# Final combine of the routed expert rows and the closing layernorm: slot-major part rows, earlier loads, and normalization split between ScalarE and VectorE

A Trainium2 kernel in raw Bass, reviewed for correctness before it was run.

## The reference

~~~python
import numpy as np
import jax
import jax.numpy as jnp
def _softmax(x, axis=-1):
    return jax.nn.softmax(x, axis=axis)
def _gelu(x):
    return jax.nn.gelu(x, approximate=True)
def _silu(x):
    return jax.nn.silu(x)
def _sigmoid(x):
    return jax.nn.sigmoid(x)
def _layernorm(x, axis=-1, eps=1e-05):
    m = jnp.mean(x, axis=axis, keepdims=True)
    v = jnp.var(x, axis=axis, keepdims=True)
    return (x - m) / jnp.sqrt(v + eps)
def _scatter_add(tgt, idx, src, axis=0):
    return tgt.at[idx].add(src)
def _segment_sum(src, seg, n):
    return jax.ops.segment_sum(src, seg, n)
kernel_name = 'mk_seq_postln_d1_jaxref_r8_3d1109'
def setup_inputs(seed: int=0):
    np.random.seed(seed)
    _w = jnp.asarray
    def _L0_attn_setup():
        import jax, jax.numpy as jnp
        import numpy as np
        NUM_HEADS = 16
        CHUNK = 64
        RMS_EPS = 1.1920928955078125e-07
        def _forward(x, w_in, w_out):
            B, S, D = x.shape
            H, hd, C = (NUM_HEADS, D // NUM_HEADS, CHUNK)
            proj = x @ w_in.T
            q, k, v, a, g = jnp.split(proj, 5, axis=-1)
            rs = lambda t: t.reshape(B, S, H, hd)
            q, k, v, a, g = map(rs, (q, k, v, a, g))
            q = q * jax.lax.rsqrt(jnp.mean(q * q, axis=-1, keepdims=True) + RMS_EPS)
            k = jnp.tanh(k)
            a = jnp.clip(jax.nn.sigmoid(a + 2.0), 0.6, 0.9995)
            u = k * v
            NC = S // C
            a_r = a.reshape(B, NC, C, H, hd).transpose(1, 0, 2, 3, 4)
            u_r = u.reshape(B, NC, C, H, hd).transpose(1, 0, 2, 3, 4)
            def step(state, au):
                a_c, u_c = au
                prefix = jnp.cumprod(a_c, axis=1)
                acc = jnp.cumsum(u_c / jnp.maximum(prefix, 1e-06), axis=1)
                states = prefix * (state[:, None] + acc)
                return (states[:, -1], states)
            state0 = jnp.zeros((B, H, hd), dtype=jnp.float32)
            _, mem = jax.lax.scan(step, state0, (a_r, u_r))
            memory = mem.transpose(1, 0, 2, 3, 4).reshape(B, S, H, hd)
            gate = jax.nn.sigmoid(g)
            y = gate * (q * memory) + (1.0 - gate) * v
            return y.reshape(B, S, D) @ w_out.T
        key = jax.random.key(seed)
        k1, k2, k3 = jax.random.split(key, 3)
        B, S, D = (2, 512, 256)
        x = jax.random.normal(k1, (B, S, D), dtype=jnp.float32)
        w_in = jax.random.normal(k2, (5 * D, D), dtype=jnp.float32) * 0.02
        w_out = jax.random.normal(k3, (D, D), dtype=jnp.float32) * 0.02
        return {'x': x, 'w_in': w_in, 'w_out': w_out}
    _L0_attn_in = _L0_attn_setup()
    def _L0_ffn_setup():
        import jax, jax.numpy as jnp
        import numpy as np
        B, S, H = (2, 64, 256)
        E, I, K = (64, 176, 6)
        NS = 2
        SH_I = I * NS
        key = jax.random.key(seed)
        ks = jax.random.split(key, 6)
        s = 0.02
        return {'hidden_states': jax.random.normal(ks[0], (B, S, H), jnp.float32), 'gate_w': jax.random.normal(ks[1], (E, H), jnp.float32) * s, 'experts_w1': jax.random.normal(ks[2], (E, I, H), jnp.float32) * s, 'experts_w2': jax.random.normal(ks[3], (E, H, I), jnp.float32) * s, 'shared_gate_up': jax.random.normal(ks[4], (2 * SH_I, H), jnp.float32) * s, 'shared_down': jax.random.normal(ks[5], (H, SH_I), jnp.float32) * s}
    _L0_ffn_in = _L0_ffn_setup()
    _d = {'L0_attn_x': _L0_attn_in['x'], 'L0_attn_w_in': _L0_attn_in['w_in'], 'L0_attn_w_out': _L0_attn_in['w_out'], 'L0_ffn_gate_w': _L0_ffn_in['gate_w'], 'L0_ffn_experts_w1': _L0_ffn_in['experts_w1'], 'L0_ffn_experts_w2': _L0_ffn_in['experts_w2'], 'L0_ffn_shared_gate_up': _L0_ffn_in['shared_gate_up'], 'L0_ffn_shared_down': _L0_ffn_in['shared_down']}
    _x0 = _d['L0_attn_x']
    _d['L0_attn_x'] = jax.random.normal(jax.random.fold_in(jax.random.key(seed), 1), (4, 256, 256), dtype=_x0.dtype)
    del _x0
    return _d
def reference(L0_attn_x, L0_attn_w_in, L0_attn_w_out, L0_ffn_gate_w, L0_ffn_experts_w1, L0_ffn_experts_w2, L0_ffn_shared_gate_up, L0_ffn_shared_down):
    def _L0_attn_ref(x, w_in, w_out):
        import jax, jax.numpy as jnp
        import numpy as np
        NUM_HEADS = 16
        CHUNK = 64
        RMS_EPS = 1.1920928955078125e-07
        def _forward(x, w_in, w_out):
            B, S, D = x.shape
            H, hd, C = (NUM_HEADS, D // NUM_HEADS, CHUNK)
            proj = x @ w_in.T
            q, k, v, a, g = jnp.split(proj, 5, axis=-1)
            rs = lambda t: t.reshape(B, S, H, hd)
            q, k, v, a, g = map(rs, (q, k, v, a, g))
            q = q * jax.lax.rsqrt(jnp.mean(q * q, axis=-1, keepdims=True) + RMS_EPS)
            k = jnp.tanh(k)
            a = jnp.clip(jax.nn.sigmoid(a + 2.0), 0.6, 0.9995)
            u = k * v
            NC = S // C
            a_r = a.reshape(B, NC, C, H, hd).transpose(1, 0, 2, 3, 4)
            u_r = u.reshape(B, NC, C, H, hd).transpose(1, 0, 2, 3, 4)
            def step(state, au):
                a_c, u_c = au
                prefix = jnp.cumprod(a_c, axis=1)
                acc = jnp.cumsum(u_c / jnp.maximum(prefix, 1e-06), axis=1)
                states = prefix * (state[:, None] + acc)
                return (states[:, -1], states)
            state0 = jnp.zeros((B, H, hd), dtype=jnp.float32)
            _, mem = jax.lax.scan(step, state0, (a_r, u_r))
            memory = mem.transpose(1, 0, 2, 3, 4).reshape(B, S, H, hd)
            gate = jax.nn.sigmoid(g)
            y = gate * (q * memory) + (1.0 - gate) * v
            return y.reshape(B, S, D) @ w_out.T
        return _forward(x, w_in, w_out)
    def _L0_ffn_ref(hidden_states, gate_w, experts_w1, experts_w2, shared_gate_up, shared_down):
        import jax, jax.numpy as jnp
        import numpy as np
        B, S, H = (2, 64, 256)
        E, I, K = (64, 176, 6)
        NS = 2
        SH_I = I * NS
        orig_shape = hidden_states.shape
        x = hidden_states.reshape(-1, orig_shape[-1])
        router_logits = x @ gate_w.T
        probs = jax.nn.softmax(router_logits, axis=-1)
        topk_w, topk_idx = jax.lax.top_k(probs, K)
        topk_w = topk_w / jnp.sum(topk_w, axis=-1, keepdims=True)
        combine = jnp.sum(jax.nn.one_hot(topk_idx, E, dtype=x.dtype) * topk_w[..., None], axis=1)
        h = jax.nn.silu(jnp.einsum('th,eih->tei', x, experts_w1))
        y = jnp.einsum('tei,ehi->teh', h, experts_w2)
        routed_out = jnp.einsum('teh,te->th', y, combine)
        gu = x @ shared_gate_up.T
        g, u = jnp.split(gu, 2, axis=-1)
        shared_out = jax.nn.silu(g) * u @ shared_down.T
        return (routed_out + shared_out).reshape(orig_shape)
    x = L0_attn_x
    x = _layernorm(x + _L0_attn_ref(x, L0_attn_w_in, L0_attn_w_out), axis=-1)
    x = _layernorm(x + _L0_ffn_ref(x, L0_ffn_gate_w, L0_ffn_experts_w1, L0_ffn_experts_w2, L0_ffn_shared_gate_up, L0_ffn_shared_down), axis=-1)
    return x
_drawn_inputs = setup_inputs
def setup_inputs(seed=0):
    import zlib
    import numpy as np
    out = dict(_drawn_inputs(seed))
    spreads = {}
    factors = {'L0_ffn_gate_w': 3.082,
     'L0_ffn_experts_w1': 2.815,
     'L0_ffn_experts_w2': 2.81,
     'L0_ffn_shared_gate_up': 2.845,
     'L0_ffn_shared_down': 2.843}
    for name, (base, spread) in spreads.items():
        noise = np.random.default_rng([zlib.crc32(name.encode()), seed]).standard_normal(out[name].shape)
        drawn = base * np.exp(spread * noise) if base else spread * noise
        out[name] = jnp.asarray(drawn.astype(out[name].dtype))
    for name, factor in factors.items():
        out[name] = (out[name] * factor).astype(out[name].dtype)
    return out
~~~

## The kernel before

This version passed the check below.

Parts that the change does not touch are left out, as marked.

~~~python
from contextlib import ExitStack
import concourse.bass as bass
from concourse import mybir
P = 128
F32 = mybir.dt.float32
BF16 = mybir.dt.bfloat16
U32 = mybir.dt.uint32
I32 = mybir.dt.int32
ALU = mybir.AluOpType
ACT = mybir.ActivationFunctionType
AX_X = mybir.AxisListType.X
B, S, D = 4, 256, 256
T = B * S
TT = T // P
TB = S // P
DC = D // P
HEADS, HD, CHUNK = 16, 16, 64
E, I, K = 64, 176, 6
IH = I // 2
SI = 2 * I
SM = [128, 128, 96]
RMS_EPS, LN_EPS = 1.1920928955078125e-07, 1e-5
W = DC * S
LANE = 2 * HEADS
PMIN, PMAX = 1e-6, 1e6
XC, XV, XI, XW = D, D + E, D + E + 8, D + E + 16
TOP = 2 * E * P
MISS = 8192.0
BIG = 3.0e38
U = 8
WU = 16
G = 4
LAG = 4
C_ID, C_TRI, C_ONE = 0, 128, 256
C_BASE = 384
C_OWN = C_BASE + E
C_IDS = C_OWN + E
C_HS = C_IDS + TT * 8
C_HX = C_HS + DC * LANE
C_TWO, C_EPS, C_RMS = C_HX + 2 * P, C_HX + 2 * P + 1, C_HX + 2 * P + 2
C_END = C_HX + 2 * P + 4
KQ, KK, KV, KA, KG = 0, 1, 2, 3, 4
BK, BV, BA, BG = 1, 2, 3, 4
QIN = (0, 6, 7, 4)
QOUT = (0, 6, 7, 0)
def build(nc, x_tok, x_t, w_in, w_out, gate, w1, w2, gu, down, const, out):
    rows_dram = nc.dram_tensor("slot_rows", [E * P, XW], F32).ap()
    part_dram = nc.dram_tensor("part_rows", [T * K, D], F32).ap()
    with ExitStack() as ctx:
        def sb(name, shape, dt=F32):
            return ctx.enter_context(nc.sbuf_tensor(name, shape, dt))
        def sem(name):
            return ctx.enter_context(nc.semaphore(name))
        bank = [ctx.enter_context(nc.psum_tensor(f"bank{i}", [P, 512], F32)) for i in range(8)]
        cst = sb("cst", [P, C_END])
        xtok = sb("xtok", [P, TT, D])
        xT = sb("xT", [P, B, DC, S])
        win = sb("win", [P, 5, DC, D])
        wout = sb("wout", [P, DC, D])
        gatew = sb("gatew", [P, DC, E])
# ... lines 61 to 63 left out
        ones = sb("ones", [P, P], BF16)
        shared_mem = sb("shared_mem", [P, 18 * W])
        (av0, av1, kk0, kk1, vv0, vv1, gg0, gg1, og0, og1, pref, wk, st, yT) = [
            shared_mem[:, i * W:(i + 1) * W] for i in range(14)]
        qn = [shared_mem[:, (14 + b) * W:(15 + b) * W] for b in range(B)]
        av, kk, vv, gg, og = (av0, av1), (kk0, kk1), (vv0, vv1), (gg0, gg1), (og0, og1)
        sq = (kk1, vv1, gg1, og1)
        xgT, hT, ysb = [shared_mem[:, i * U * D:(i + 1) * U * D].rearrange("p (u d) -> p u d", u=U)
                        for i in range(3)]
        heads = sb("heads", [P, W])
        msq = sb("msq", [P, S])
        rsq = sb("rsq", [P, S])
        res = sb("res", [P, TB, D])
        bst = sb("bst", [P, TB, 6])
        mv = sb("mv", [P, TB, 2])
        rstd = sb("rstd", [P, TB])
        x1 = sb("x1", [P, TT, XW])
        base = sb("base", [P, TT, D])
        x1T = sb("x1T", [P, DC, T])
        top = sb("top", [P, TB, 8])
        ntop = sb("ntop", [P, TB])
        left = sb("left", [P, TB, E])
        lg = sb("lg", [P, TB, E])
        mask = sb("mask", [P, TT, E], BF16)
        ex = sb("ex", [P, TB, E])
        den = sb("den", [P, TB])
        fits = sb("fits", [P, TT, E])
        place_v = sb("place_v", [P, TB, E])
        slot = sb("slot", [P, TT * K], U32)
        sg = [sb(f"sg{i}", [P, 512]) for i in range(2)]
        hsh = sb("hsh", [P, 3, T])
        w1r = sb("w1r", [P, WU, DC * I])
        w2r = sb("w2r", [P, WU, 2 * D])
        parts = w2r[:].rearrange("p u d -> p (u d)")[:, 0:4 * K * D].rearrange("p (n d) -> p n d", n=4)
        xg = sb("xg", [P, U, XW])
        same = sb("same", [P, G, 8])
        found = sb("found", [P, G])
        wts = sb("wts", [P, E])
        rid = sb("rid", [P, E], U32)
        fmv = sb("fmv", [P, TT, 2])
        fstd = sb("fstd", [P, TT])
        cnt = sb("cnt", [P, E])
        meta = sb("meta", [1, 1], I32)
        over_w = sb("over_w", [P, TT, E])
        over_z = sb("over_z", [P, TT * K], U32)
        over_f = sb("over_f", [P, TT, K])
        ident = cst[:, C_ID:C_ID + P]
        x_loaded = [sem(f"x_loaded{b}") for b in range(B)]
        k_loaded = [sem(f"k_loaded{i}") for i in range(5)]
        loaded = [sem(f"loaded{i}") for i in range(7)]
        LX, LWOUT, LGATE, LGU, LDN, LCST, LDN2 = range(7)
        warm = sem("warm")
        zero_ready = sem("zero_ready")
        rows_zeroed = sem("rows_zeroed")
        tri_ready = sem("tri_ready")
        q_ready = sem("q_ready")
        q_squared = sem("q_squared")
        q_copied = sem("q_copied")
        sumsq_ready = sem("sumsq_ready")
        msq_ready = sem("msq_ready")
        rsq_ready = sem("rsq_ready")
        qscale_ready = sem("qscale_ready")
        qn_ready = sem("qn_ready")
        proj_ready = sem("proj_ready")
        evac = sem("evac")
        kv_ready = sem("kv_ready")
# ... lines 130 to 151 left out
        sh_y_ready = sem("sh_y_ready")
        sh_y_used = sem("sh_y_used")
        cnt_ready = sem("cnt_ready")
        meta_ready = sem("meta_ready")
        w_ready = [sem(f"w_ready{u}") for u in range(WU)]
        xg_ready = [sem(f"xg_ready{u}") for u in range(U)]
        put = [sem(f"put{u}") for u in range(U)]
        found_ready = sem("found_ready")
        xt_ready = sem("xt_ready")
        xt_copied = sem("xt_copied")
        h_ready = sem("h_ready")
        silu_ready = sem("silu_ready")
        ymm_ready = sem("ymm_ready")
        y_copied = sem("y_copied")
        routed_done = sem("routed_done")
        over_zero = sem("over_zero")
        over_zidx = sem("over_zidx")
        over_loaded = sem("over_loaded")
        over_h = sem("over_h")
        over_silu = sem("over_silu")
        over_ymm = sem("over_ymm")
        over_added = sem("over_added")
        over_step = sem("over_step")
        sp_turn = sem("sp_turn")
        parts_loaded = [sem(f"parts_loaded{i}") for i in range(4)]
        parts_used = sem("parts_used")
        fvar_ready = sem("fvar_ready")
        fstd_ready = sem("fstd_ready")
        fin_ready = sem("fin_ready")
        out_stored = sem("out_stored")
        dstep = sem("dstep")
        block = ctx.enter_context(nc.Block())
        @block.sync
        def _(sp):
            for kind in (KQ, KA, KK, KV, KG):
                sp.dma_start(win[:, kind], w_in[kind].rearrange("p (c n) -> p c n", c=DC)).then_inc(k_loaded[kind], 16)
                if kind == KQ:
                    sp.dma_start(cst[:], const).then_inc(loaded[LCST], 16)
            sp.dma_start(wout[:], w_out.rearrange("(c p) n -> p c n", p=P)).then_inc(loaded[LWOUT], 16)
            sp.dma_start(xtok[:], x_tok.rearrange("(t p) d -> p t d", p=P)).then_inc(loaded[LX], 16)
            sp.dma_start(gatew[:], gate.rearrange("(c p) n -> p c n", p=P)).then_inc(loaded[LGATE], 16)
            sp.wait_ge(zero_ready, 1)
            sp.dma_start(rows_dram.rearrange("(p n u) w -> p n (u w)", p=P, u=U),
                         xg[:].rearrange("p u w -> p (u w)")[:, None, :].broadcast_to([P, E // U, U * XW])
                         ).then_inc(rows_zeroed, 16)
            sp.dma_start(guw[:], gu.rearrange("(c p) n -> p c n", p=P)).then_inc(loaded[LGU], 16)
            sp.dma_start(downw[:, 0:2, :], down[0:2 * P].rearrange("(c p) n -> p c n", p=P)).then_inc(loaded[LDN], 16)
            sp.dma_start(downw[0:SM[2], 2, :], down[2 * P:SI]).then_inc(loaded[LDN2], 16)
            def load_weights(e):
                sp.dma_start(w1r[:, e % WU, :], w1[e * P:(e + 1) * P, :]).then_inc(w_ready[e % WU], 16)
                sp.dma_start(w2r[0:IH, e % WU, :], w2[e * IH:(e + 1) * IH, :]).then_inc(w_ready[e % WU], 16)
            def load_rows(e):
                sp.dma_start(xg[:, e % U, :], rows_dram[e * P:(e + 1) * P, :]).then_inc(xg_ready[e % U], 16)
            for e in range(WU):
                load_weights(e)
            sp.wait_ge(scattered, 16 * TT * K)
            for e in range(U):
                load_rows(e)
            for e in range(U, E):
                sp.wait_ge(xt_ready, e - U + 1)
                sp.wait_ge(found_ready, (e - U) // G + 1)
                load_rows(e)
                if e + U < E:
                    sp.wait_ge(ymm_ready, e - U + 1)
                    load_weights(e + U)
            sp.wait_ge(meta_ready, 1)
            over = sp.value_load(meta[0:1, 0:1], min_val=0, max_val=1)
            with sp.If(over > 0):
                sp.wait_ge(ymm_ready, E)
                with sp.Fori(0, E) as n:
                    sp.dma_start(w1r[:, 0, :], w1[bass.ds(n * P, P), :]).then_inc(over_loaded, 16)
                    sp.dma_start(w2r[0:IH, 0, :], w2[bass.ds(n * IH, IH), :]).then_inc(over_loaded, 16)
                    sp.wait_ge(over_ymm, TT * n + TT)
                    sp.sem_inc(sp_turn, 1)
            sp.wait_ge(routed_done, 1)
            rows = part_dram.rearrange("(t p k) d -> t p (k d)", p=P, k=K)
            def load_parts(t):
                sp.dma_start(parts[:, t % 4, :], rows[t]).then_inc(parts_loaded[t % 4], 16)
            for t in range(4):
                load_parts(t)
            for t in range(4, TT):
                sp.wait_ge(parts_used, t - 3)
                load_parts(t)
            for t in range(TT):
                sp.wait_ge(fin_ready, t + 1)
                sp.dma_start(out[t * P:(t + 1) * P, :], base[:, t, :]).then_inc(out_stored, 16)
            sp.wait_ge(out_stored, 16 * TT)
        @block.gpsimd
        def _(pool):
            nc.gpsimd.memset(xg[:], 0.0).then_inc(zero_ready, 1)
            def gates(b):
                i = b % 2
                pool.wait_ge(evac, 5 * b + 3)
                nc.gpsimd.tensor_tensor(kk[i], kk[i], vv[i], ALU.mult).then_inc(kv_ready, 1)
                pool.wait_ge(evac, 5 * b + 4)
                pool.wait_ge(qn_ready, b + 1)
                nc.gpsimd.tensor_tensor(gg[i], gg[i], qn[b], ALU.mult).then_inc(gated_q_ready, 1)
                pool.wait_ge(evac, 5 * b + 5)
                nc.gpsimd.tensor_tensor(og[i], og[i], vv[i], ALU.mult).then_inc(gated_v_ready, 1)
            def spread(b, i):
                pool.wait_ge(slot_ready, b + 1)
                for n in range((b * TB + i) * K, (b * TB + i + 1) * K):
                    nc.gpsimd.indirect_dma_start(rows_dram, bass.IndirectOffsetOnAxis(ap=slot[:, n:n + 1], axis=0),
                                                 x1[:, n // K, :], None, bounds_check=E * P - 1, oob_is_err=False
                                                 ).then_inc(scattered, 16)
            for b in range(B - 1):
                gates(b)
            pool.wait_ge(rows_zeroed, 16)
            spread(0, 0)
# ... lines 261 to 265 left out
            def put_rows(e):
                pool.wait_ge(found_ready, e // G + 1)
                pool.wait_ge(y_copied, e + 1)
                nc.gpsimd.indirect_dma_start(part_dram, bass.IndirectOffsetOnAxis(ap=rid[:, e:e + 1], axis=0),
                                             ysb[:, e % U, :], None, bounds_check=T * K - 1, oob_is_err=False
                                             ).then_inc(put[e % U], 16)
            for e in range(E):
                put_rows(e)
            for u in range(U):
                pool.wait_ge(put[u], 16 * (E // U))
            pool.wait_ge(meta_ready, 1)
            over = pool.value_load(meta[0:1, 0:1], min_val=0, max_val=1)
            with pool.If(over > 0):
# ... lines 279 to 281 left out
                for n in range(TT * K):
                    nc.gpsimd.indirect_dma_start(part_dram, bass.IndirectOffsetOnAxis(ap=over_z[:, n:n + 1], axis=0),
                                                 ysb[:, 0, :], None, bounds_check=T * K - 1, oob_is_err=False
                                                 ).then_inc(over_step, 16)
                pool.wait_ge(over_step, 16 * TT * K)
                pool.wait_ge(over_added, E * (TT + 1))
            pool.sem_inc(routed_done, 1)
        @block.scalar
        def _(act):
            for b in range(B):
                act.dma_start(xT[:, b], x_t[b].rearrange("p (c t) -> p c t", c=DC)).then_inc(x_loaded[b], 16)
            act.wait_ge(warm, 1)
            nc.scalar.activation(fstd[:, 0:1], fstd[:, 1:2], ACT.Sqrt)
            for b in range(B):
                act.wait_ge(q_copied, b + 1)
                nc.scalar.activation(sq[b], qn[b], ACT.Square).then_inc(q_squared, 1)
            act.wait_ge(loaded[LCST], 16)
            act.wait_ge(sumsq_ready, B)
            nc.scalar.activation(msq[:], bank[5][:, 0:S], ACT.Sqrt, bias=cst[:, C_RMS:C_RMS + 1]).then_inc(msq_ready, 1)
            def keep(b):
                i = b % 2
                if b >= 2:
                    act.wait_ge(y_ready, b - 1)
                act.wait_ge(proj_ready, 4 * b + 1)
                nc.scalar.activation(av[i][:], bank[BA][:], ACT.Sigmoid, bias=cst[:, C_TWO:C_TWO + 1]).then_inc(evac, 1)
                act.wait_ge(proj_ready, 4 * b + 2)
                nc.scalar.activation(kk[i][:], bank[BK][:], ACT.Tanh).then_inc(evac, 1)
                act.wait_ge(proj_ready, 4 * b + 3)
                nc.scalar.activation(vv[i][:], bank[BV][:], ACT.Copy).then_inc(evac, 1)
                act.wait_ge(proj_ready, 4 * b + 4)
                nc.scalar.activation(gg[i][:], bank[BG][:], ACT.Sigmoid).then_inc(evac, 1)
                nc.scalar.activation(og[i][:], bank[BG][:], ACT.Sigmoid, scale=-1.0).then_inc(evac, 1)
            def root(b):
                act.wait_ge(var_ready, b + 1)
                if b > 0:
                    act.wait_ge(x1_ready, b)
                nc.scalar.activation(rstd[:], mv[:, :, 1], ACT.Sqrt, bias=cst[:, C_EPS:C_EPS + 1]).then_inc(rstd_ready, 1)
            def keep_x1t(b):
                act.wait_ge(x1t_ready, b + 1)
                nc.scalar.activation(x1T[:, :, b * S:(b + 1) * S],
                                     bank[6][:].rearrange("p (c t) -> p c t", c=DC), ACT.Copy).then_inc(x1t_copied, 1)
            def power(b):
                act.wait_ge(ntop_ready, b + 1)
                if b > 0:
                    act.wait_ge(slot_ready, b)
                for i in range(TB):
                    nc.scalar.activation(ex[:, i, :], lg[:, i, :], ACT.Exp,
                                         bias=ntop[:, i:i + 1]).then_inc(exp_ready, 1)
            def shared_gate(n):
                m = SM[n % 3]
                act.wait_ge(sh_gu_ready, 2 * n + 1)
                if n >= 2:
                    act.wait_ge(sh_h_ready, n - 1)
                nc.scalar.activation(sg[n % 2][0:m, :], bank[1 + n % 2][0:m, :], ACT.Silu).then_inc(sh_silu_ready, 1)
            keep(0)
# ... lines 337 to 353 left out
            def silu(e):
                act.wait_ge(h_ready, e + 1)
                if e >= U:
                    act.wait_ge(ymm_ready, e - U + 1)
                nc.scalar.activation(hT[0:IH, e % U, :], bank[2 + e % 4][0:IH, 0:2 * P], ACT.Silu).then_inc(silu_ready, 1)
            def weigh_y(e):
                act.wait_ge(found_ready, e // G + 1)
                if e >= U:
                    act.wait_ge(put[e % U], 16 * (e // U))
                act.wait_ge(ymm_ready, e + 1)
                nc.scalar.activation(ysb[:, e % U, :], bank[6 + e % 2][:, 0:D], ACT.Copy,
                                     scale=wts[:, e:e + 1]).then_inc(y_copied, 1)
            for s in range(1, E + 3):
                if s <= E:
                    silu(s - 1)
                if s >= 3:
                    weigh_y(s - 3)
            act.wait_ge(meta_ready, 1)
            over = act.value_load(meta[0:1, 0:1], min_val=0, max_val=1)
            with act.If(over > 0):
                with act.Fori(0, E) as n:
                    for t in range(TT):
                        act.wait_ge(over_h, TT * n + t + 1)
                        nc.scalar.activation(hT[0:IH, 0, :], bank[2][0:IH, 0:2 * P], ACT.Silu).then_inc(over_silu, 1)
            for t in range(TT):
                act.wait_ge(fvar_ready, t + 1)
                nc.scalar.activation(fstd[:, t:t + 1], fmv[:, t, 1:2], ACT.Sqrt,
                                     bias=cst[:, C_EPS:C_EPS + 1]).then_inc(fstd_ready, 1)
        @block.tensor
        def _(pe):
            mm, tp = nc.tensor.matmul, nc.tensor.transpose
            def project(out, kind, b):
                for c2 in range(DC):
                    for c in range(DC):
                        last = mm(out[:, c2 * S:(c2 + 1) * S], win[:, kind, c, c2 * P:(c2 + 1) * P],
                                  xT[:, b, c, :], start=(c == 0), stop=(c == DC - 1))
                return last
            def sum_squares(b):
                pe.wait_ge(q_squared, b + 1)
                for c in range(DC):
                    last = mm(bank[5][b * LANE:(b + 1) * LANE, 0:S],
                              cst[:, C_HS + c * LANE:C_HS + (c + 1) * LANE],
                              sq[b][:, c * S:(c + 1) * S], start=(c == 0), stop=(c == DC - 1))
                last.then_inc(sumsq_ready, 1)
            def spread_scale(b):
                r = slice(b * LANE, (b + 1) * LANE)
                for c in range(DC):
                    last = mm(bank[QOUT[b]][:, c * S:(c + 1) * S], cst[r, C_HX + c * P:C_HX + (c + 1) * P],
                              rsq[r, :], start=True, stop=True)
                last.then_inc(qscale_ready, 1)
            def kinds(b, which):
                for bk, kind, done in which:
                    if b == 0:
                        pe.wait_ge(k_loaded[kind], 16)
                    else:
                        pe.wait_ge(evac, 5 * (b - 1) + done)
                    project(bank[bk], kind, b).then_inc(proj_ready, 1)
            A_K_V = ((BA, KA, 1), (BK, KK, 2), (BV, KV, 3))
            GATE = ((BG, KG, 5),)
            def attend(b):
                pe.wait_ge(y_ready, b + 1)
                if b == 0:
                    pe.wait_ge(loaded[LWOUT], 16)
                    pe.wait_ge(qn_ready, B)
                else:
                    pe.wait_ge(attn_used, b)
                for i in range(TB):
# ... lines 421 to 433 left out
            def logits(b):
                pe.wait_ge(x1t_copied, b + 1)
                if b == 0:
                    pe.wait_ge(loaded[LGATE], 16)
                    pe.wait_ge(msq_ready, 1)
                else:
                    pe.wait_ge(logit_copied, b)
                for i in range(TB):
# ... lines 442 to 445 left out
            def ranks(b):
                pe.wait_ge(mask_ready, b + 1)
                if b == 0:
                    pe.wait_ge(tri_ready, 2)
                else:
                    pe.wait_ge(rank_used, b)
                for i in range(TB):
# ... lines 453 to 473 left out
            def shared_down(half):
# ... lines 475 to 479 left out
                for t in range(TT // 2 * half, TT // 2 * (half + 1)):
                    if t >= 2:
                        pe.wait_ge(sh_y_used, t - 1)
                    for n, m in enumerate(SM):
                        last = mm(bank[6 + t % 2][:, 0:D], hsh[0:m, n, t * P:(t + 1) * P], downw[0:m, n, :],
                                  start=(n == 0), stop=(n == 2))
                    last.then_inc(sh_y_ready, 1)
# ... lines 487 to 590 left out
        def _(dve):
            v = nc.vector
            steps = [0]
            def link(ins):
                steps[0] += 1
                ins.then_inc(dstep, 1)
                dve.wait_ge(dstep, steps[0])
            v.memset(fstd[:, 1:2], 1.0).then_inc(warm, 1)
            link(v.memset(heads[:], 0.0))
            link(v.memset(heads[:].rearrange("p (n s) -> p n s", s=CHUNK)[:, :, 0], 1.0))
# ... lines 601 to 608 left out
            def scale_q(b):
                dve.wait_ge(qscale_ready, b + 1)
                v.tensor_tensor(qn[b], qn[b], bank[QOUT[b]][:], ALU.mult).then_inc(qn_ready, 1)
            def prefix(b):
                a = av[b % 2]
                dve.wait_ge(evac, 5 * b + 1)
                link(v.tensor_scalar(a[:], a[:], 0.6, 0.9995, ALU.max, ALU.min))
                link(v.tensor_tensor_scan(pref, heads[:], a[:], 0.0, ALU.max, ALU.mult))
                link(v.memset(a[:, S:S + 1], 0.0))
            def recur(b):
                i = b % 2
                dve.wait_ge(kv_ready, b + 1)
                link(v.scalar_tensor_tensor(wk, pref, PMIN, kk[i], ALU.min, ALU.mult))
                link(v.tensor_tensor_scan(st, av[i][:], wk, 0.0, ALU.mult, ALU.add))
                dve.wait_ge(gated_q_ready, b + 1)
                link(v.scalar_tensor_tensor(wk, st, PMAX, gg[i], ALU.mult, ALU.mult))
                dve.wait_ge(gated_v_ready, b + 1)
                if b > 0:
                    dve.wait_ge(attn_ready, b)
                v.tensor_tensor(yT, wk, og[i], ALU.add).then_inc(y_ready, 1)
            def moments(b):
                dve.wait_ge(attn_ready, b + 1)
                if b == 0:
                    dve.wait_ge(loaded[LX], 16)
                v.tensor_tensor(res[:], bank[7][:].rearrange("p (t d) -> p t d", t=TB),
                                xtok[:, b * TB:(b + 1) * TB, :], ALU.add).then_inc(attn_used, 1)
                dve.wait_ge(attn_used, b + 1)
                for i in range(TB):
                    link(v.bn_stats(bst[:, i, :], res[:, i, :]))
                for i in range(TB):
                    ins = v.bn_aggr(mv[:, i, :], bst[:, i, :])
                ins.then_inc(var_ready, 1)
            def norm(b):
                dve.wait_ge(rstd_ready, b + 1)
                link(v.reciprocal(rstd[:], rstd[:]))
                for i in range(TB):
                    ins = v.tensor_scalar(x1[:, b * TB + i, 0:D], res[:, i, :], mv[:, i, 0:1], rstd[:, i:i + 1],
                                          ALU.subtract, ALU.mult)
                ins.then_inc(x1_ready, 1)
                dve.wait_ge(x1_ready, b + 1)
            def choose(b):
# ... lines 650 to 654 left out
                for i in range(TB):
                    link(v.max(left[:, i, 0:8], lg[:, i, :]))
                v.tensor_scalar(ntop[:], left[:, :, 0], -1.0, None, ALU.mult).then_inc(ntop_ready, 1)
                link(v.tensor_copy(top[:, :, 0:6], left[:, :, 0:6]))
                for i in range(TB):
                    link(v.match_replace(left[:, i, :], top[:, i, :], lg[:, i, :], -BIG))
                v.tensor_scalar(mask[:, b * TB:(b + 1) * TB, :], left[:], -0.5 * BIG, None, ALU.is_lt).then_inc(mask_ready, 1)
                dve.wait_ge(mask_ready, b + 1)
            def place(b):
# ... lines 664 to 666 left out
                for i in range(TB):
                    link(v.scalar_tensor_tensor(ex[:, i, :], ex[:, i, :], 1.0, mask[:, t0 + i, :], ALU.mult, ALU.mult,
                                                accum_out=den[:, i:i + 1]))
                link(v.reciprocal(den[:], den[:]))
                for i in range(TB):
                    link(v.tensor_scalar(x1[:, t0 + i, XC:XC + E], ex[:, i, :], den[:, i:i + 1], None, ALU.mult))
                dve.wait_ge(rank_ready, b + 1)
                rank = bank[0][:, 0:TB * E].rearrange("p (t e) -> p t e", t=TB)
                link(v.scalar_tensor_tensor(fits[:, t0:t1, :], rank, P - 0.5, m, ALU.is_lt, ALU.mult))
                v.tensor_tensor(place_v[:], cst[:, None, C_BASE:C_BASE + E].broadcast_to([P, TB, E]), rank,
                                ALU.subtract).then_inc(rank_used, 1)
                dve.wait_ge(rank_used, b + 1)
                link(v.tensor_tensor(place_v[:], place_v[:], fits[:, t0:t1, :], ALU.mult))
                for i in range(TB):
                    link(v.max(x1[:, t0 + i, XV:XV + 8], place_v[:, i, :]))
                v.tensor_scalar(slot[:, t0 * K:t1 * K].rearrange("p (t k) -> p t k", k=K), x1[:, t0:t1, XV:XV + K],
                                -1.0, float(TOP), ALU.mult, ALU.add).then_inc(slot_ready, 1)
            def shared_h(n):
                m, half = SM[n % 3], n // 3
                dve.wait_ge(sh_gu_ready, 2 * n + 2)
                dve.wait_ge(sh_silu_ready, n + 1)
                v.tensor_tensor(hsh[0:m, n % 3, half * (T // 2):(half + 1) * (T // 2)], sg[n % 2][0:m, :],
                                bank[3 + n % 2][0:m, :], ALU.mult).then_inc(sh_h_ready, 1)
            def add_shared(half):
                for t in range(TT // 2 * half, TT // 2 * (half + 1)):
                    dve.wait_ge(sh_y_ready, t + 1)
                    v.tensor_tensor(base[:, t, :], x1[:, t, 0:D], bank[6 + t % 2][:, 0:D], ALU.add).then_inc(sh_y_used, 1)
            dve.wait_ge(msq_ready, 1)
            v.reciprocal(rsq[:], msq[:]).then_inc(rsq_ready, 1)
            prefix(0)
            for b in range(B):
# ... lines 698 to 727 left out
            dve.wait_ge(cnt_ready, 1)
            link(v.tensor_scalar(cnt[:], bank[5][:, 0:E], P + 0.5, None, ALU.is_gt))
            link(v.tensor_reduce(found[:, 0:1], cnt[:], AX_X, ALU.max))
            v.tensor_copy(meta[:], found[0:1, 0:1]).then_inc(meta_ready, 1)
            dve.wait_ge(meta_ready, 1)
            def look(g):
# ... lines 734 to 736 left out
                own = cst[:, C_OWN + g * G:C_OWN + (g + 1) * G]
                link(v.tensor_tensor(same[:], xg[:, u:u + G, XV:XV + 8], own[:, :, None].broadcast_to([P, G, 8]),
                                     ALU.is_equal))
                link(v.tensor_tensor(same[:], same[:], xg[:, u:u + G, XI:XI + 8], ALU.mult))
                link(v.tensor_reduce(found[:], same[:], AX_X, ALU.add))
                for j in range(G):
                    e = g * G + j
                    v.tensor_copy(wts[:, e:e + 1], xg[:, u + j, XC + e:XC + e + 1])
                v.tensor_scalar(rid[:, g * G:(g + 1) * G], found[:], MISS, None, ALU.add).then_inc(found_ready, 1)
            def keep_x(e):
                if e >= U:
                    dve.wait_ge(h_ready, e - U + 1)
                dve.wait_ge(xt_ready, e + 1)
                v.tensor_copy(xgT[:, e % U, :], bank[e % 2][:, 0:D]).then_inc(xt_copied, 1)
            for e in range(E):
                keep_x(e)
                if e % G == 0:
                    look(e // G)
            over_n = dve.value_load(meta[0:1, 0:1], min_val=0, max_val=1)
            with dve.If(over_n > 0):
                v.tensor_scalar(over_w[:], fits[:], -1.0, 1.0, ALU.mult, ALU.add).then_inc(over_zidx, 1)
                v.tensor_scalar(over_f[:], x1[:, :, XV:XV + K], 0.5, -MISS, ALU.is_lt, ALU.mult).then_inc(over_zidx, 1)
                dve.wait_ge(over_zidx, 2)
                v.tensor_tensor(over_w[:], over_w[:], x1[:, :, XC:XC + E], ALU.mult).then_inc(over_zidx, 1)
                v.tensor_tensor(over_f[:], over_f[:], x1[:, :, XI:XI + K], ALU.add).then_inc(over_zidx, 1)
                dve.wait_ge(over_zidx, 4)
                v.tensor_scalar(over_z[:].rearrange("p (t k) -> p t k", k=K), over_f[:], 2 * MISS, None,
                                ALU.add).then_inc(over_zidx, 1)
                dve.wait_ge(over_zidx, 5)
                with dve.Fori(0, E) as n:
                    v.tensor_copy(found[:, 0:1], over_w[:, 0, bass.ds(n, 1)]).then_inc(over_added, 1)
                    for t in range(TT):
                        dve.wait_ge(over_ymm, TT * n + t + 1)
                        v.scalar_tensor_tensor(base[:, t, :], bank[6][:, 0:D], over_w[:, t, bass.ds(n, 1)], base[:, t, :],
                                               ALU.mult, ALU.add).then_inc(over_added, 1)
            def finish(t):
                dve.wait_ge(fstd_ready, t + 1)
                link(v.reciprocal(fstd[:, t:t + 1], fstd[:, t:t + 1]))
                v.tensor_scalar(base[:, t, :], base[:, t, :], fmv[:, t, 0:1], fstd[:, t:t + 1],
                                ALU.subtract, ALU.mult).then_inc(fin_ready, 1)
            H = K * D // 2
            for t in range(TT):
                dve.wait_ge(parts_loaded[t % 4], 16 * (t // 4 + 1))
                p = parts[:, t % 4, :]
                link(v.tensor_tensor(p[:, 0:H], p[:, 0:H], p[:, H:2 * H], ALU.add))
                link(v.tensor_tensor(p[:, 0:D], p[:, 0:D], p[:, D:2 * D], ALU.add))
                link(v.tensor_tensor(base[:, t, :], base[:, t, :], p[:, 2 * D:3 * D], ALU.add))
                v.tensor_tensor(base[:, t, :], base[:, t, :], p[:, 0:D], ALU.add).then_inc(parts_used, 1)
                dve.wait_ge(parts_used, t + 1)
                link(v.bn_stats(bst[:, 0, :], base[:, t, :]))
                v.bn_aggr(fmv[:, t, :], bst[:, 0, :]).then_inc(fvar_ready, 1)
                if t > 0:
                    finish(t - 1)
            finish(TT - 1)
def constants():
    import numpy as np
    c = np.zeros((P, C_END), np.float32)
    p = np.arange(P)
    c[:, C_ID:C_ID + P] = np.eye(P)
    c[:, C_TRI:C_TRI + P] = p[:, None] < p[None, :]
    c[:, C_ONE:C_ONE + P] = 1.0
    c[:, C_BASE:C_BASE + E] = TOP - P * np.arange(E)
    c[:, C_OWN:C_OWN + E] = TOP - P * np.arange(E) - p[:, None]
    ids = np.zeros((P, TT, 8))
    ids[:, :, 0:K] = (np.arange(TT)[None, :, None] * P + p[:, None, None]) * K + np.arange(K) - MISS
    c[:, C_IDS:C_IDS + TT * 8] = ids.reshape(P, TT * 8)
    c[:, C_TWO] = 2.0
    c[:, C_EPS] = LN_EPS
    c[:, C_RMS] = RMS_EPS
    for n in range(DC):
        head = n * (P // HD) + p // HD
        for half in range(2):
            c[p, C_HS + n * LANE + half * HEADS + head] = 1.0 / HD
        for b in range(B):
            c[b * LANE + head, C_HX + n * P + p] = 1.0
    return c
def kernel(**inputs):
    import numpy as np
    import concourse.bacc as bacc
    from concourse.bass_utils import run_bass_kernel_spmd
    nc = bacc.Bacc("TRN2", target_bir_lowering=False, num_devices=1)
    x = np.ascontiguousarray(inputs["L0_attn_x"]).reshape(T, D)
    w1 = np.asarray(inputs["L0_ffn_experts_w1"])
    w2 = np.asarray(inputs["L0_ffn_experts_w2"])
    arrays = {
        "x_tok": x,
        "x_t": x.reshape(B, S, DC, P).transpose(0, 3, 2, 1).reshape(B, P, DC * S),
        "w_in": np.asarray(inputs["L0_attn_w_in"]).reshape(5, D, DC, P).transpose(0, 3, 2, 1).reshape(5, P, DC * D),
        "w_out": np.asarray(inputs["L0_attn_w_out"]).T,
        "gate": np.asarray(inputs["L0_ffn_gate_w"]).T,
        "w1": w1.reshape(E, I, DC, P).transpose(0, 3, 2, 1).reshape(E * P, DC * I),
        "w2": w2.reshape(E, D, 2, IH).transpose(0, 3, 2, 1).reshape(E * IH, 2 * D),
        "gu": np.asarray(inputs["L0_ffn_shared_gate_up"]).T,
        "down": np.asarray(inputs["L0_ffn_shared_down"]).T,
        "const": constants(),
    }
    arrays = {k: np.ascontiguousarray(a) for k, a in arrays.items()}
    aps = [nc.dram_tensor(k, a.shape, F32, kind="ExternalInput").ap() for k, a in arrays.items()]
    out = nc.dram_tensor("out", [T, D], F32, kind="ExternalOutput").ap()
# ... lines 836 to 839 left out
~~~

## The change

The tail is reorganized so that expert results are stored slot-major in `part_rows`. Each whole slot plane of `[P, TT * D]` except the last is then loaded in one DMA and added to `base` in one wide VectorE instruction. A token's slots are sorted by ascending expert, so slot `k` is complete once expert `E - K + k` has been stored; the loads therefore start before the last experts finish, into buffers that are dead by then. The closing layernorm works on pairs of tiles, with ScalarE applying scale and shift to most tiles and VectorE finishing the last one, so that the two engines overlap with the output stores.

~~~diff
--- before.py
+++ after.py
@@ -93,16 +93,21 @@
         sg = [sb(f"sg{i}", [P, 512]) for i in range(2)]
         hsh = sb("hsh", [P, 3, T])
         w1r = sb("w1r", [P, WU, DC * I])
         w2r = sb("w2r", [P, WU, 2 * D])
-        parts = w2r[:].rearrange("p u d -> p (u d)")[:, 0:4 * K * D].rearrange("p (n d) -> p n d", n=4)
+        TD = TT * D
+        parts = [xtok[:].rearrange("p t d -> p (t d)"), xT[:].rearrange("p b c s -> p (b c s)"),
+                 win[:].rearrange("p k c n -> p (k c n)")[:, 0:TD], hsh[:].rearrange("p n t -> p (n t)")[:, 0:TD],
+                 shared_mem[:, 3 * U * D:3 * U * D + TD]]
+        parts.append(parts[0])
         xg = sb("xg", [P, U, XW])
         same = sb("same", [P, G, 8])
         found = sb("found", [P, G])
         wts = sb("wts", [P, E])
         rid = sb("rid", [P, E], U32)
         fmv = sb("fmv", [P, TT, 2])
         fstd = sb("fstd", [P, TT])
+        fshift = sb("fshift", [P, TT])
         cnt = sb("cnt", [P, E])
         meta = sb("meta", [1, 1], I32)
         over_w = sb("over_w", [P, TT, E])
         over_z = sb("over_z", [P, TT * K], U32)
@@ -172,13 +177,14 @@
         over_ymm = sem("over_ymm")
         over_added = sem("over_added")
         over_step = sem("over_step")
         sp_turn = sem("sp_turn")
-        parts_loaded = [sem(f"parts_loaded{i}") for i in range(4)]
+        parts_loaded = [sem(f"parts_loaded{i}") for i in range(7)]
         parts_used = sem("parts_used")
         fvar_ready = sem("fvar_ready")
         fstd_ready = sem("fstd_ready")
-        fin_ready = sem("fin_ready")
+        scale_ready = sem("scale_ready")
+        fin_ready = [sem(f"fin_ready{i}") for i in range(2)]
         out_stored = sem("out_stored")
         dstep = sem("dstep")
         block = ctx.enter_context(nc.Block())
         @block.sync
@@ -222,19 +228,24 @@
                     sp.dma_start(w1r[:, 0, :], w1[bass.ds(n * P, P), :]).then_inc(over_loaded, 16)
                     sp.dma_start(w2r[0:IH, 0, :], w2[bass.ds(n * IH, IH), :]).then_inc(over_loaded, 16)
                     sp.wait_ge(over_ymm, TT * n + TT)
                     sp.sem_inc(sp_turn, 1)
-            sp.wait_ge(routed_done, 1)
-            rows = part_dram.rearrange("(t p k) d -> t p (k d)", p=P, k=K)
-            def load_parts(t):
-                sp.dma_start(parts[:, t % 4, :], rows[t]).then_inc(parts_loaded[t % 4], 16)
-            for t in range(4):
-                load_parts(t)
-            for t in range(4, TT):
-                sp.wait_ge(parts_used, t - 3)
-                load_parts(t)
+                sp.wait_ge(routed_done, 1)
+            rows = part_dram.rearrange("(k p t) d -> k p (t d)", k=K, p=P)
+            for k in range(K):
+                if k == 0:
+                    for e in range(E - K - U + 1, E - K + 1):
+                        sp.wait_ge(put[e % U], 16 * (e // U + 1))
+                else:
+                    sp.wait_ge(put[(E - K + k) % U], 16 * ((E - K + k) // U + 1))
+                if k == K - 1:
+                    sp.wait_ge(parts_used, 1)
+                for h in range(2 if k == K - 1 else 1):
+                    n = TD // 2 if k == K - 1 else TD
+                    sp.dma_start(parts[k][:, h * n:(h + 1) * n], rows[k][:, h * n:(h + 1) * n]
+                                 ).then_inc(parts_loaded[k + h], 16)
             for t in range(TT):
-                sp.wait_ge(fin_ready, t + 1)
+                sp.wait_ge(fin_ready[t % 2], t // 2 + 1)
                 sp.dma_start(out[t * P:(t + 1) * P, :], base[:, t, :]).then_inc(out_stored, 16)
             sp.wait_ge(out_stored, 16 * TT)
         @block.gpsimd
         def _(pool):
@@ -374,12 +385,22 @@
                 with act.Fori(0, E) as n:
                     for t in range(TT):
                         act.wait_ge(over_h, TT * n + t + 1)
                         nc.scalar.activation(hT[0:IH, 0, :], bank[2][0:IH, 0:2 * P], ACT.Silu).then_inc(over_silu, 1)
-            for t in range(TT):
-                act.wait_ge(fvar_ready, t + 1)
-                nc.scalar.activation(fstd[:, t:t + 1], fmv[:, t, 1:2], ACT.Sqrt,
+            def root_f(g):
+                act.wait_ge(fvar_ready, g + 1)
+                nc.scalar.activation(fstd[:, g * TB:(g + 1) * TB], fmv[:, g * TB:(g + 1) * TB, 1], ACT.Sqrt,
                                      bias=cst[:, C_EPS:C_EPS + 1]).then_inc(fstd_ready, 1)
+            def scale_f(t):
+                act.wait_ge(scale_ready, t // TB + 1)
+                nc.scalar.activation(base[:, t, :], base[:, t, :], ACT.Identity, bias=fshift[:, t:t + 1],
+                                     scale=fstd[:, t:t + 1]).then_inc(fin_ready[t % 2], 1)
+            for g in range(TT // TB):
+                root_f(g)
+                if g > 0:
+                    scale_f(TB * g - 2)
+                    scale_f(TB * g - 1)
+            scale_f(TT - 2)
         @block.tensor
         def _(pe):
             mm, tp = nc.tensor.matmul, nc.tensor.transpose
             def project(out, kind, b):
@@ -768,27 +789,37 @@
                     for t in range(TT):
                         dve.wait_ge(over_ymm, TT * n + t + 1)
                         v.scalar_tensor_tensor(base[:, t, :], bank[6][:, 0:D], over_w[:, t, bass.ds(n, 1)], base[:, t, :],
                                                ALU.mult, ALU.add).then_inc(over_added, 1)
-            def finish(t):
-                dve.wait_ge(fstd_ready, t + 1)
-                link(v.reciprocal(fstd[:, t:t + 1], fstd[:, t:t + 1]))
-                v.tensor_scalar(base[:, t, :], base[:, t, :], fmv[:, t, 0:1], fstd[:, t:t + 1],
-                                ALU.subtract, ALU.mult).then_inc(fin_ready, 1)
-            H = K * D // 2
-            for t in range(TT):
-                dve.wait_ge(parts_loaded[t % 4], 16 * (t // 4 + 1))
-                p = parts[:, t % 4, :]
-                link(v.tensor_tensor(p[:, 0:H], p[:, 0:H], p[:, H:2 * H], ALU.add))
-                link(v.tensor_tensor(p[:, 0:D], p[:, 0:D], p[:, D:2 * D], ALU.add))
-                link(v.tensor_tensor(base[:, t, :], base[:, t, :], p[:, 2 * D:3 * D], ALU.add))
-                v.tensor_tensor(base[:, t, :], base[:, t, :], p[:, 0:D], ALU.add).then_inc(parts_used, 1)
-                dve.wait_ge(parts_used, t + 1)
-                link(v.bn_stats(bst[:, 0, :], base[:, t, :]))
-                v.bn_aggr(fmv[:, t, :], bst[:, 0, :]).then_inc(fvar_ready, 1)
-                if t > 0:
-                    finish(t - 1)
-            finish(TT - 1)
+            flat = base[:].rearrange("p t d -> p (t d)")
+            for k in range(K - 1):
+                dve.wait_ge(parts_loaded[k], 16)
+                v.tensor_tensor(flat, flat, parts[k], ALU.add).then_inc(parts_used, 1)
+                dve.wait_ge(parts_used, k + 1)
+            def last_add(g):
+                dve.wait_ge(parts_loaded[K - 1 + g // 2], 16)
+                c = slice(g * TB * D, (g + 1) * TB * D)
+                link(v.tensor_tensor(flat[:, c], flat[:, c], parts[K - 1][:, c], ALU.add))
+                for i in range(TB):
+                    link(v.bn_stats(bst[:, i, :], base[:, g * TB + i, :]))
+                for i in range(TB):
+                    ins = v.bn_aggr(fmv[:, g * TB + i, :], bst[:, i, :])
+                ins.then_inc(fvar_ready, 1)
+            def scale(g):
+                r = fstd[:, g * TB:(g + 1) * TB]
+                dve.wait_ge(fstd_ready, g + 1)
+                link(v.reciprocal(r, r))
+                v.scalar_tensor_tensor(fshift[:, g * TB:(g + 1) * TB], fmv[:, g * TB:(g + 1) * TB, 0], -1.0, r,
+                                       ALU.mult, ALU.mult).then_inc(scale_ready, 1)
+            for g in range(TT // TB):
+                last_add(g)
+                if g > 0:
+                    scale(g - 1)
+            scale(TT // TB - 1)
+            dve.wait_ge(scale_ready, TT // TB)
+            t = TT - 1
+            v.tensor_scalar(base[:, t, :], base[:, t, :], fmv[:, t, 0:1], fstd[:, t:t + 1],
+                            ALU.subtract, ALU.mult).then_inc(fin_ready[t % 2], 1)
 def constants():
     import numpy as np
     c = np.zeros((P, C_END), np.float32)
     p = np.arange(P)
@@ -797,9 +828,9 @@
     c[:, C_ONE:C_ONE + P] = 1.0
     c[:, C_BASE:C_BASE + E] = TOP - P * np.arange(E)
     c[:, C_OWN:C_OWN + E] = TOP - P * np.arange(E) - p[:, None]
     ids = np.zeros((P, TT, 8))
-    ids[:, :, 0:K] = (np.arange(TT)[None, :, None] * P + p[:, None, None]) * K + np.arange(K) - MISS
+    ids[:, :, 0:K] = np.arange(K) * T + p[:, None, None] * TT + np.arange(TT)[None, :, None] - MISS
     c[:, C_IDS:C_IDS + TT * 8] = ids.reshape(P, TT * 8)
     c[:, C_TWO] = 2.0
     c[:, C_EPS] = LN_EPS
     c[:, C_RMS] = RMS_EPS
~~~

## The check

The check is the build for the chip, then a run in the instruction-level simulator with its race detector on. The run must end, and the outputs must be finite and agree with the reference within bounds. The ways it can end:

A. it passes
B. a data race: two accesses to the same memory (SBUF, PSUM or DRAM) that nothing orders, a PSUM bank conflict among them
C. a semaphore race: a wait that different increments can meet, or an increment or clear that is not ordered with a wait and can change what the wait sees
D. deadlock or hang: instructions wait on each other for ever, whether the build finds the cycle, the simulator stops, or the run times out
E. NaN or inf turns up in an output or on the way
F. wrong values: finite, but they differ from the reference by more than the check allows
G. a read of memory that was never written or still holds another tile's data, or an access out of bounds
H. the build refuses the kernel: no space, an operand or instruction that the hardware rules do not allow, or a check of the builder such as low-precision accumulation
I. the chip stops the program with an error

## The review, before the run

**Row numbering.** The new ids are `np.arange(K) * T + p * TT + t - MISS`, and the read view is `"(k p t) d -> k p (t d)"`. Both name row k·1024 + 8p + t, at most 6143, and match the layout of `base`. `MISS` still sends absent rows out of bounds.

**Early loads.** `place_v` is TOP − 128e − rank, and `v.max` sorts it in descending order, so slot k holds the k-th smallest expert, at most 58 + k.
- For k = 0 the waits cover e = 51..58, one per `put` semaphore. Later planes add e = 59..63.
- Store e + 8 cannot start before store e lands, because `weigh_y` waits on `put`. The counts are therefore unambiguous.
- With overflow the sorting argument breaks, but `sp.wait_ge(routed_done, 1)` sits inside the `If` and covers that case.
- A detector that charged each indirect store with the whole of `part_dram` would object to these loads. By actual rows they are disjoint, and the earlier version already had unordered indirect stores to one tensor.

**Reused buffers.** `xtok`, `xT` and the 2048-column slices of `win` and `hsh` all fit.
- `shared_mem[:, 6144:8192]` covers `st`, `yT`, `qn[0]` and `qn[1]`, and lies clear of `xgT`, `hT` and `ysb`.
- Their last readers finish before the expert phase, and the `found_ready`, `y_copied` and `put` chain orders them before the loads.
- `parts[5]` is `xtok` again, guarded by `sp.wait_ge(parts_used, 1)`.

**Loads against adds.** `parts_loaded` has seven semaphores, each raised once by 16. Groups 0–1 wait on index 5 and groups 2–3 on index 6, which matches the 1024-column halves.

**Statistics.** `fvar_ready`, `fstd_ready` and `scale_ready` each count to 4 and have one producer each. VectorE runs add(0), add(1), scale(0), add(2), scale(1), add(3), scale(2), scale(3). ScalarE runs root 0, root 1, tiles 0–1, root 2, tiles 2–3, root 3, tiles 4–5, tile 6. No cycle appears. The shift is −mean·rstd, so the numerics are sound. Identity is cheap filler in every table set.

**Output semaphores, the place of least trust.** SP waits `sp.wait_ge(fin_ready[t % 2], t // 2 + 1)`.
- `fin_ready[0]` is raised only by ScalarE, for tiles 0, 2, 4 and 6. That is safe.
- `fin_ready[1]` is raised by ScalarE for tiles 1, 3 and 5, and by VectorE for tile 7 through the closing `v.tensor_scalar(...).then_inc(fin_ready[t % 2], 1)`.

The wait for tile 5 is ≥ 3 and is meant for `scale_f(5)`. Before tile 7, VectorE waits for its own `scale_ready` and, inside `scale(3)`, for `fstd_ready` ≥ 4, its last wait on ScalarE. That last increment comes from `root_f(3)`. On ScalarE `root_f(3)` follows `scale_f(3)` but precedes `scale_f(4)` and `scale_f(5)`.

VectorE's increment is thus ordered after tiles 1 and 3 and unordered with tile 5. Either increment can take `fin_ready[1]` from 2 to 3.

The bad order is also the likely one. After `root_f(3)` ScalarE has two activations of 256 columns to run, each with two pointer operands. By the Trainium skill's page "ScalarE: Activation LUTs" each costs roughly 370 ns plus 213 ns, less some overlap. VectorE has two tiny operations and one 256-column `tensor_scalar`.

SP can pass tile 4's wait, find `fin_ready[1]` already at 3, and store `base[:, 5, :]` while `scale_f(5)` is still rewriting it. A data race and possibly an unnormalized tile follow from that, but the ambiguous wait comes first. A separate semaphore for tile 7, or a VectorE wait on ScalarE's tile 5, would close it.

**Space.** `fshift` adds 32 bytes per partition and five semaphores are added; neither is close to a limit.

Chances: A 6%, B 16%, C 71%, D 1%, E 1%, F 3%, G 1%, H 1%, I 0%.

Forecast: C.

## The result

The version failed with a semaphore race.

~~~text
SemaphoreRace: SP (I-494) waits for semaphore $218 fin_ready1 >= 3, which can be met by Activation (I-1789) (incremented it to 3) and also by DVE (I-4161) (incremented it to 4): on hardware the wait may pass after either.
~~~

## The repair

A later version passed the same check. Against the failing version:

~~~diff
--- before.py
+++ after.py
@@ -177,19 +177,20 @@
         over_ymm = sem("over_ymm")
         over_added = sem("over_added")
         over_step = sem("over_step")
         sp_turn = sem("sp_turn")
         parts_loaded = [sem(f"parts_loaded{i}") for i in range(7)]
         parts_used = sem("parts_used")
         fvar_ready = sem("fvar_ready")
         fstd_ready = sem("fstd_ready")
         scale_ready = sem("scale_ready")
-        fin_ready = [sem(f"fin_ready{i}") for i in range(2)]
+        fin_ready = sem("fin_ready")
+        fin_last = sem("fin_last")
         out_stored = sem("out_stored")
         dstep = sem("dstep")
         block = ctx.enter_context(nc.Block())
         @block.sync
         def _(sp):
             for kind in (KQ, KA, KK, KV, KG):
                 sp.dma_start(win[:, kind], w_in[kind].rearrange("p (c n) -> p c n", c=DC)).then_inc(k_loaded[kind], 16)
                 if kind == KQ:
                     sp.dma_start(cst[:], const).then_inc(loaded[LCST], 16)
@@ -238,19 +239,22 @@
                 else:
                     sp.wait_ge(put[(E - K + k) % U], 16 * ((E - K + k) // U + 1))
                 if k == K - 1:
                     sp.wait_ge(parts_used, 1)
                 for h in range(2 if k == K - 1 else 1):
                     n = TD // 2 if k == K - 1 else TD
                     sp.dma_start(parts[k][:, h * n:(h + 1) * n], rows[k][:, h * n:(h + 1) * n]
                                  ).then_inc(parts_loaded[k + h], 16)
             for t in range(TT):
-                sp.wait_ge(fin_ready[t % 2], t // 2 + 1)
+                if t < TT - 1:
+                    sp.wait_ge(fin_ready, t + 1)
+                else:
+                    sp.wait_ge(fin_last, 1)
                 sp.dma_start(out[t * P:(t + 1) * P, :], base[:, t, :]).then_inc(out_stored, 16)
             sp.wait_ge(out_stored, 16 * TT)
         @block.gpsimd
         def _(pool):
             nc.gpsimd.memset(xg[:], 0.0).then_inc(zero_ready, 1)
             def gates(b):
                 i = b % 2
                 pool.wait_ge(evac, 5 * b + 3)
                 nc.gpsimd.tensor_tensor(kk[i], kk[i], vv[i], ALU.mult).then_inc(kv_ready, 1)
@@ -387,19 +391,19 @@
                         act.wait_ge(over_h, TT * n + t + 1)
                         nc.scalar.activation(hT[0:IH, 0, :], bank[2][0:IH, 0:2 * P], ACT.Silu).then_inc(over_silu, 1)
             def root_f(g):
                 act.wait_ge(fvar_ready, g + 1)
                 nc.scalar.activation(fstd[:, g * TB:(g + 1) * TB], fmv[:, g * TB:(g + 1) * TB, 1], ACT.Sqrt,
                                      bias=cst[:, C_EPS:C_EPS + 1]).then_inc(fstd_ready, 1)
             def scale_f(t):
                 act.wait_ge(scale_ready, t // TB + 1)
                 nc.scalar.activation(base[:, t, :], base[:, t, :], ACT.Identity, bias=fshift[:, t:t + 1],
-                                     scale=fstd[:, t:t + 1]).then_inc(fin_ready[t % 2], 1)
+                                     scale=fstd[:, t:t + 1]).then_inc(fin_ready, 1)
             for g in range(TT // TB):
                 root_f(g)
                 if g > 0:
                     scale_f(TB * g - 2)
                     scale_f(TB * g - 1)
             scale_f(TT - 2)
         @block.tensor
         def _(pe):
             mm, tp = nc.tensor.matmul, nc.tensor.transpose
@@ -812,19 +816,19 @@
                                        ALU.mult, ALU.mult).then_inc(scale_ready, 1)
             for g in range(TT // TB):
                 last_add(g)
                 if g > 0:
                     scale(g - 1)
             scale(TT // TB - 1)
             dve.wait_ge(scale_ready, TT // TB)
             t = TT - 1
             v.tensor_scalar(base[:, t, :], base[:, t, :], fmv[:, t, 0:1], fstd[:, t:t + 1],
-                            ALU.subtract, ALU.mult).then_inc(fin_ready[t % 2], 1)
+                            ALU.subtract, ALU.mult).then_inc(fin_last, 1)
 def constants():
     import numpy as np
     c = np.zeros((P, C_END), np.float32)
     p = np.arange(P)
     c[:, C_ID:C_ID + P] = np.eye(P)
     c[:, C_TRI:C_TRI + P] = p[:, None] < p[None, :]
     c[:, C_ONE:C_ONE + P] = 1.0
     c[:, C_BASE:C_BASE + E] = TOP - P * np.arange(E)
     c[:, C_OWN:C_OWN + E] = TOP - P * np.arange(E) - p[:, None]
~~~

## Why

**The fault.** SP stores the finished tiles in order and takes two semaphores by parity: `sp.wait_ge(fin_ready[t % 2], t // 2 + 1)`. The work is not divided by parity. ScalarE finishes tiles 0 to 6 through `scale_f`, and VectorE finishes tile 7 with a closing `v.tensor_scalar`. Both end in `.then_inc(fin_ready[t % 2], 1)`.

Counted out, `fin_ready[0]` gets tiles 0, 2, 4 and 6, all from ScalarE. `fin_ready[1]` gets tiles 1, 3 and 5 from ScalarE and tile 7 from VectorE. SP's wait for tile 5 is `fin_ready[1]` ≥ 5 // 2 + 1 = 3, which is the wait in the message.

**What orders the two producers.** Before tile 7, VectorE waits for `fstd_ready` ≥ 4 in `scale(3)` and then for its own `scale_ready` ≥ 4. The fourth `fstd_ready` comes from `root_f(3)`. ScalarE's program order is root 0, root 1, tiles 0 and 1, root 2, tiles 2 and 3, root 3, tiles 4 and 5, tile 6.

VectorE's increment therefore comes after those of tiles 1 and 3. Nothing orders it against tile 5. From a value of 2, either engine can supply the third count.

**How the message arises.** The only VectorE increment of this semaphore is tile 7, so that is I-4161. ScalarE took the value to 3 with its third increment, so I-1789 is `scale_f(5)`. In the simulated run ScalarE came first (to 3) and VectorE second (to 4). The checker objects because the order could have been the other way.

The other waits on `fin_ready[1]` hold by the same count. Values 1 and 2 can only come from tiles 1 and 3. Value 4 needs all four increments, so it is met only when tiles 1, 3, 5 and 7 have all finished.

**The repair.** `fin_ready` becomes one semaphore that only `scale_f` raises. ScalarE works through tiles 0 to 6 in order, so `sp.wait_ge(fin_ready, t + 1)` for t < 7 means that tile t is done. VectorE raises `fin_last` once, and SP waits for it only at t = 7.

Each of these two semaphores now has one producer, and every threshold on them names one increment. This is a cure, not a silencing: the store of `base[:, 5, :]` now waits for `scale_f(5)` in every order of events.

The line that does the work is the move of VectorE's increment to `fin_last`, together with SP's matching wait. Merging the two parity semaphores into one is not needed for the cure. `fin_ready[0]` never had a second producer, and keeping parity for tiles 0 to 6 beside a separate `fin_last` should also serve (not run).

The repair leaves the new row numbering, the early loads, the reused buffers, the shift and scale arithmetic and the seven `parts_loaded` semaphores as they were. The repaired version passed with them, so they did not cause this failure.

**Not settled.** The message does not say whether the failing version's output was wrong in the order that was simulated. Nothing shown says whether the check's inputs take the overflow branch. Which engine would win on a chip is not shown either.

## On a chip

It could do harm on a chip: if VectorE finishes tile 7 before ScalarE finishes tile 5, SP may store `base[:, 5, :]` before or during its in-place normalization, and wrong rows can leave the kernel, with nothing in its code to show it. This rests on the code and the tool's "on hardware the wait may pass after either", and on the Trainium skill's page "Trainium Architecture — The Big Picture", which says that engines run in parallel and synchronize only through semaphores. How often that order would occur is not shown.

## The review in hindsight

The review was right in letter and cause. The deciding step was to list the producers of each parity semaphore by tile, which put "ScalarE for tiles 1, 3 and 5, and by VectorE for tile 7" on `fin_ready[1]`. It then followed `fstd_ready` ≥ 4 back to `root_f(3)` and found that it precedes `scale_f(5)`. This singled out the threshold of 3 that the tool named.

One claim was not borne out by the simulated run: "The bad order is also the likely one." The message shows ScalarE bringing the semaphore to 3 and VectorE to 4, so the simulated order was the good one. The review put nanoseconds on ScalarE's two activations but none on VectorE's three instructions, so the comparison was half made. The forecast did not depend on it, because the missing ordering is enough.

The first remedy it offered, "A separate semaphore for tile 7", is the heart of the repair that passed. The other, a VectorE wait on ScalarE's tile 5, is not run.

## What to carry to other kernels

When work that one engine did is divided between two, list for every semaphore which engine raises it on which trip, and compare that with every threshold that is waited for. Indexing semaphores by parity or slot does not by itself keep the producers apart if the division between engines follows another rule, such as "all but the last tile". Where two engines raise one semaphore, an intermediate threshold identifies an event only if something orders the increments that could bring the semaphore to it. Here a semaphore per producer removed the question between the two engines.
